# A change to a kernel

A Trainium2 kernel in raw Bass. Each change is traced through the code before it is run; then its result is given, and at the end why.

## The inputs

The reference program's inputs, by name, type and shape:

~~~text
x: float32 [4, 1024, 256]
ctx_1024: float32 [4, 77, 256]
mask_Bx1xSxS2_if1: int32 [4, 1, 1024, 77]
L0_attn_Wq: float32 [256, 256]
L0_attn_Wk: float32 [256, 256]
L0_attn_Wv: float32 [256, 256]
L0_attn_Wf1: float32 [256, 16]
L0_attn_Wf2: float32 [16, 256]
L0_attn_Wg: float32 [256, 16]
L0_attn_Wo1: float32 [256, 16]
L0_attn_Wo2: float32 [16, 256]
L0_attn_ln_w: float32 [256]
L0_attn_Wout: float32 [256, 256]
L0_xattn_Wq: float32 [256, 256]
L0_xattn_Wk: float32 [256, 256]
L0_xattn_Wv: float32 [256, 256]
L0_xattn_Wo: float32 [256, 256]
L0_xattn_bo: float32 [256]
L0_ffn_centroids: float32 [8, 256]
L0_ffn_routing_bias: float32 [8]
L0_ffn_Wfc_r: float32 [8, 1024, 256]
L0_ffn_Wproj_r: float32 [8, 256, 1024]
L0_ffn_Wfc_sh: float32 [2, 1024, 256]
L0_ffn_Wproj_sh: float32 [2, 256, 1024]
~~~

## The kernel

This version passes the check below. Parts that the changes do not touch are left out, as marked.

~~~python
from contextlib import ExitStack
import concourse.bass as bass
from concourse import mybir
F32 = mybir.dt.float32
I32 = mybir.dt.int32
ALU = mybir.AluOpType
ACT = mybir.ActivationFunctionType
AX = mybir.AxisListType
B, N, D = 4, 1024, 256
H, HD = 16, 16
SK = 77
NSH, NR, F = 2, 8, 1024
NE = NSH + NR
P = 128
KC = D // P
# ... lines 16 to 20 left out
CH = 2
NV = 2 * CH
NCH = 32
SB = CH * NCH
NSB = N // SB
R = P // SB
Q = P // NCH
# ... lines 28 to 37 left out
QK = 2
MAX_PASSES = W // P
LN_EPS = 1e-5
NORM_EPS = 1e-12
QSCALE = HD ** -0.5
MASKED = 1e30
MAX_ALL = 2 * W // P + NR - 1
REGION = MAX_ALL + 2
# ... lines 46 to 52 stand in the diff
LAY_KEPT = LAY + 2 * CH
KC_SLOTS = W_COL, K_COL, V_COL, E_COL, XK_COL = range(5)
EXPERTS = range(NE)
LATE = NE - 5
REST = NE - 2
# ... lines 58 to 60 left out
def decoder_layer(nc, x, xT, ctxT, mask, wkv, wqr, wf1, wf2, wg, wo1, wo2, ln_w, wout,
                  cqT, ckT, cvT, coT, cbo, centT, rbias, wfcT, wpT, out):
    with ExitStack() as ctx:
# ... lines 64 to 68 left out
        before, ones = sb("before", [P, P]), sb("ones", [P, P])
        head_mask = sb("head_mask", [P, 8])
        pair_mask = sb("pair_mask", [P, QK])
        neg_half, neg_one, ln_eps = sb("neg_half", [P, H]), sb("neg_one", [P, H]), sb("ln_eps", [P, B])
# ... lines 73 to 75 left out
        w_kv = sb("w_kv", [P, KC, 2 * D])
        w_q = sb("w_q", [P, KC, D])
        w_f1 = sb("w_f1", [P, KC, HD])
        low_rank = sb("low_rank", [4 * HD + 1, D])
        w_f2, w_o2, c_bo = low_rank[0:HD], low_rank[2 * HD:3 * HD], low_rank[4 * HD:4 * HD + 1]
        w_g = sb("w_g", [P, KC, H])
        w_o1 = sb("w_o1", [P, KC, HD])
        w_out = sb("w_out", [P, KC, D])
        lnw = sb("lnw", [P, KC])
        c_q = sb("c_q", [P, KC, D])
        c_o = sb("c_o", [P, KC, D])
        cent = sb("cent", [P, KC, 2, NR])
        r_bias = sb("r_bias", [1, B, 2, NR])
        keys = sb("keys", [P, KC, B, QK, SK])
        vals = sb("vals", [SK, B, H // 2, 3 * HD])
        pair_ones = sb("pair_ones", [SK, 3 * HD])
# ... lines 92 to 95 left out
        imask = sb("imask", [P, B, SK], I32)
        cap = sb("cap", [P, B, SK])
        probs = sb("probs", [P, B, H, SK])
        least = sb("least", [P, B, H])
        eT = sb("eT", [P, H, P])
# ... lines 101 to 134 left out
        xtp = sb("xtp", [P, KC, B, SB])
        xf1T = sb("xf1T", [HD, CH, P])
        graw = sb("graw", [P, CH, H])
        vec = sb("vec", [P, CH, 5, D])
        fbuf = sb("fbuf", [P, CH, D])
        qbuf = sb("qbuf", [P, CH, D])
        beta = sb("beta", [P, CH, H])
        zp = sb("zp", [P, CH, D])
        fk = vec[:, :, E_COL]
        tree = sb("tree", [P, CH, H, 8])
        hsum = sb("hsum", [P, 4, CH, H])
        dots = sb("dots", [P, 2, CH, H])
        coef = sb("coef", [P, CH, H, NV])
# ... lines 148 to 156 left out
        otm = sb("otm", [P, CH, H, 2, HV])
        ps = ctx.enter_context(nc.psum_tensor("ps", [P, 8, 512], F32))
        in_rows = [nc.dram_tensor(f"in_rows{i}", (REGION * P, D), F32, kind="Internal").ap() for i in range(2)]
        out_rows = [nc.dram_tensor(f"out_rows{i}", (REGION * P, D), F32, kind="Internal").ap() for i in range(2)]
        ACC, UP, STATE, A0, A1, PRE = 0, 2, 4, 5, 6, 7
        TURNED = UP, UP + 1, A0
        WEIGHED = A1, PRE
        KV = A0, A1
        LOW = {False: (PRE, ACC), True: (PRE, UP + 1)}
        QUERY = {False: ACC + 1, True: UP}
# ... lines 167 to 173 stand in the diff
         route, w_done, picked, pos_ps, bounds_done, bounds_seen_pe, bounds_seen_act, gx_ps, gx_sb, xo1_ps,
         xo1_sb, gate_ps, gate_sb, gated, wout_scaled, gT_ps, gT_sb, wout_ps, x_plus, sh_ps, sh_gelu,
# ... lines 176 to 182 stand in the diff
            gated wout_scaled gT_ps gT_sb wout_ps x_plus sh_ps sh_gelu expert_used0 expert_used1 acc_ps
            acc_sb warm rows_done scattered xg_in turn_ps xg_sb up_ps gelu_done y_ps y_sb y_stored
            y_complete gathered combined rows_zeroed""".split())
        expert_in, expert_used = (expert_in0, expert_in1), (expert_used0, expert_used1)
        ln_stats, ln_seen, ln_mv, ln_rstd, ln_out = ([sem(f"{what}{kind}") for kind in range(4)] for what in
# ... lines 188 to 202 left out
        def prep_before(sb_at):
            return sb_at and sb_at * PREP + max(sb_at - KEEP, 0) * (PREP_KEPT - PREP) - (PREP - PREP_FIRST)
# ... lines 205 to 218 left out
        def _(sp):
            def load_xt(sb_at):
                if later(sb_at):
                    sp.wait_ge(prep_b_ps, sb_at * CH)
                for c in range(KC):
                    sp.dma_start(xtp[:, c], xT_v[:, c, :, sb_at * SB:(sb_at + 1) * SB] if isinstance(sb_at, int)
                                 else xT_v[:, c, :, bass.ds(sb_at * SB, SB)]).then_inc(xt_in, 16)
            def load_expert(i):
                sp.dma_start(fc[:, i % 2], wfc_v[i]).then_inc(expert_in[i % 2], 16)
                sp.dma_start(pj[:, i % 2], wp_v[i]).then_inc(expert_in[i % 2], 16)
            def load_tile(m):
                sp.dma_start(xin[:, :, :], one(x, m).rearrange("m g b d -> g (m b) d")).then_inc(tile_in, 16)
                sp.dma_start(imask[:, :, :], one(mask, m).rearrange("m g b k -> g (m b) k")).then_inc(mask_in, 16)
            def next_tile(m):
                sp.wait_ge(ln_out[LN_1], m * B)
                sp.wait_ge(cap_done, m)
                load_tile(m)
            def next_expert(m, i):
                sp.wait_ge(expert_used[i % 2], m * (NE // 2) + (i // 2 + 1))
                load_expert((i + 2) % NE)
            def store_tile(m):
                sp.wait_ge(ln_out[LN_3], m * B + B)
                sp.dma_start(one(out, m).rearrange("m g b d -> g (m b) d"), y_out[:, :, :]).then_inc(out_stored, 16)
            def store_o(sb_at):
                sp.wait_ge(o_ready, sb_at - (KEEP - 1))
                for i in range(CH):
                    n = max(-(-(O_FIRST - sb_at * SB - i) // CH), 0)
                    at = sb_at % R * SB + i
                    for b in range(B):
                        sp.dma_start(o_rows[at + CH * n:at + CH * (NCH - 1) + 1:CH, b],
                                     otm[b * NCH + n:(b + 1) * NCH, i].rearrange("n h a v -> n (h a v)")).then_inc(o_stored, 16)
            def period(p, m=None, f=None, load=None, bound=False, ahead=R, stores=(None,) * R):
                def xt(j):
# ... lines 252 to 259 left out
                xt(0)
                if bound:
# ... lines 262 to 267 left out
                    xt(1)
# ... lines 269 to 285 left out
                xt(1)
# ... lines 287 to 289 left out
                    store_tile(f)
                for e in EXPERTS[1:4]:
                    used(m, e)
                outputs(1)
                used(m, 4)
# ... lines 295 to 310 stand in the diff
            sp.dma_start(r_bias[:, :, 1], row(rbias).unsqueeze(1).to_broadcast([1, B, NR])).then_inc(xattn_w_in, 16)
            sp.dma_start(lnw[:, :], ln_w.rearrange("(c p) -> p c", p=P), allow_slow_non_contiguous=True).then_inc(xattn_w_in, 16)
            load_expert(0)
            load_expert(1)
            sp.wait_ge(pool_const, 1)
            for dst in (*in_rows, *out_rows):
                sp.dma_start(dst.rearrange("(p r) d -> p r d", p=P), o_rows[:, 0:1].to_broadcast([P, REGION, D])
# ... lines 318 to 327 left out
            sp.wait_ge(out_stored, 16 * TILES + 1)
        @block.tensor
        def _(pe):
            mm = nc.tensor.matmul
            def prepare(sb_at, acc_busy=False):
                at = sb_at * CH
                low, query = LOW[acc_busy], QUERY[acc_busy]
                xt = [[xtp[:, c].rearrange("p b (n i) -> p i b n", i=CH)[:, i] for c in range(KC)] for i in range(CH)]
                pe.wait_ge(xt_in, sb_at * (16 * KC) + 16 * KC)
                if later(at):
                    pe.wait_ge(kv_sb, at)
                for i in range(CH):
                    for c in range(KC):
                        mm(ps[0:HD, low[i], 0:P], w_f1[:, c], xt[i][c], start=c == 0, stop=c == KC - 1)
                    for c in range(KC):
                        ins = mm(ps[:, low[i], P:P + H], xt[i][c], w_g[:, c], start=c == 0, stop=c == KC - 1)
                    ins.then_inc(prep_a_ps, 1)
                for i in range(CH):
                    for c in range(KC):
                        mm(ps[:, KV[i], :], xt[i][c], w_kv[:, c], start=c == 0, stop=c == KC - 1)
                    if isinstance(sb_at, int) and sb_at >= KEEP:
                        for c in range(KC):
                            mm(ps[:, query, i * D:(i + 1) * D], xt[i][c], w_q[:, c], start=c == 0, stop=c == KC - 1)
# ... lines 351 to 356 stand in the diff
                        i = nc.tensor.transpose(ps[:, A0 + c, b * P:(b + 1) * P], src[:, b, c * P:(c + 1) * P], ident[:, :])
                    i.then_inc(done, 1)
            def gate_rows(n):
                pe.wait_ge(tile_in, n * 16 + (FIRST_BOUND * 16 + 16))
                turn(xin, gx_ps)
                pe.wait_ge(gx_sb, n * 2 + 2)
                for c in range(KC):
                    i = mm(ps[2 * HD:3 * HD, A0, :], w_o1[:, c], xtf[:, c], start=c == 0, stop=c == KC - 1)
                i.then_inc(xo1_ps, 1)
                pe.wait_ge(xo1_sb, n + 1)
                for b in range(B):
                    i = mm(ps[:, A0 + b // 2, (b % 2) * D:(b % 2 + 1) * D], xo1T[:, b * P:(b + 1) * P], w_o2,
                           start=True, stop=True)
                i.then_inc(gate_ps, 1)
            def project_rows(n):
# ... lines 372 to 374 left out
                for b in range(B):
                    for c in range(KC):
                        i = mm(ps[:, A0 + b // 2, (b % 2) * D:(b % 2 + 1) * D], xtf[:, c, b * P:(b + 1) * P],
                               w_out[:, c], start=c == 0, stop=c == KC - 1)
                i.then_inc(wout_ps, 1)
            def queries(m):
# ... lines 381 to 383 left out
                for half in range(KC):
                    for c in range(KC):
                        i = mm(ps[:, A0 + half, :], c_q[:, c, half * P:(half + 1) * P], xtf[:, c],
# ... lines 387 to 389 left out
            def scores(m):
                for b in range(B):
                    for two in range(2):
                        if b:
                            pe.wait_ge(sc_sb, m * (2 * B) + (2 * b + two - 1))
                        for half in range(2):
                            for j in range(2):
                                rows = slice(QK * HD * (2 * two + j), QK * HD * (2 * two + j + 1))
                                i = mm(ps[:, (UP, A0)[two] + j, half * QK * SK:(half + 1) * QK * SK],
                                       qT[rows, half, b * P:(b + 1) * P], keys[rows, half, b].rearrange("p h k -> p (h k)"),
                                       start=True, stop=True, tile_position=(rows.start, 0))
                        i.then_inc(sc_ps, 1)
            def turn_weights(m, b):
                pe.wait_ge(exp_done, m * B + (b + 1))
                for q in range(H // QH):
                    nth = b * (H // QH) + q
                    if nth >= len(TURNED):
                        pe.wait_ge(eT_sb, m * (4 * B) + (nth - len(TURNED) + 1))
                    for h in range(QH):
                        i = nc.tensor.transpose(ps[0:SK, TURNED[nth % len(TURNED)], h * P:(h + 1) * P], probs[:, b, q * QH + h], ident[:, :])
                    i.then_inc(eT_ps, 1)
            def weigh_values(m, b):
# ... lines 412 to 414 left out
                for odd in range(2):
                    for c in range(KC):
                        for pair, bank, done in ((vals[:, b], WEIGHED[c], attT_ps), (pair_ones[:, :].unsqueeze(1).to_broadcast([SK, H // 2, 3 * HD]), ACC + c, spread_ps)):
# ... lines 418 to 421 left out
                            if b == B - 1 and odd:
                                i.then_inc(done, 1)
# ... lines 424 to 455 left out
            def shared(m, e, between=lambda: None, late=lambda: None):
# ... lines 457 to 460 left out
                def up(g):
                    pe.wait_ge(sh_gelu, m * (2 * FG) + (e * FG + g + 1))
                    for c in range(KC):
                        ins = mm(ps[:, UP + g % 2, :], fc[:, par, c, g * P:(g + 1) * P], x2T[:, c],
                                 start=c == 0, stop=c == KC - 1)
                    ins.then_inc(sh_ps, 1)
                def down(g, behind=lambda: None):
                    pe.wait_ge(sh_gelu, m * (2 * FG) + (e * FG + g + 3))
                    for b in range(B):
                        if b % 2 == 0:
                            behind()
                        ins = mm(ps[:, ACC + b // 2, (b % 2) * D:(b % 2 + 1) * D], hT[:, g % 4, b * P:(b + 1) * P], pj[:, par, g],
# ... lines 473 to 480 left out
                for g in range(4, FG):
                    ins = down(g, late)
                ins.then_inc(expert_used[par], 1)
# ... lines 484 to 541 left out
            def period(p, m=None, f=None, bound=False, preps=Q, upcoming=None, begun=False, begin=False):
# ... lines 543 to 545 left out
                def banks_read(q):
                    done = p * Q + (min(q, preps - 1) + CH + 1)
                    pe.wait_ge(kv_sb, min(done, NSB * CH) if isinstance(p, int) else done)
# ... lines 549 to 597 left out
                if m is not None:
# ... lines 599 to 601 left out
                    for e in own:
                        if begin and e == own[-1]:
                            pe.wait_ge(route, m * ROUTE + ROUTE)
                            pe.wait_ge(acc_sb, m * 2 + 3)
                            prepare((p + 1) * R + 1)
                        routed(m, e, *bounds_of[e])
                if m == LAST:
# ... lines 609 to 616 stand in the diff
                    i = mm(ps[:, UP + half, 0:B * SK], hT[:, 2, c * D + half * P:c * D + (half + 1) * P], hT[:, c, 0:B * SK],
                           start=c == 0, stop=c == KC - 1)
                i.then_inc(ctx_k_ps, 1)
            pe.wait_ge(kv_sb, CH)
            for b in range(B):
                for c in range(KC):
# ... lines 623 to 630 stand in the diff
                period(p, p, p - 1)
            period(4, 4, 3, begin=True)
            period(5, None, 4, upcoming=5, begun=True)
            period(6, 5, bound=True, upcoming=6, begin=True)
            period(7, 6, 5, bound=True, preps=CH, upcoming=7, begun=True)
            period(8, 7, 6, bound=True, preps=0)
        @block.scalar
        def _(act):
            fn = nc.scalar.activation
            def prepare(sb_at, acc_busy=False):
                at = sb_at * CH
                low, query = LOW[acc_busy], QUERY[acc_busy]
                for i in range(CH):
                    act.wait_ge(prep_a_ps, at + i + 1)
                    fn(xf1T[:, i], ps[0:HD, low[i], 0:P], ACT.Copy).then_inc(xf1_sb, 1)
                    fn(graw[:, i], ps[:, low[i], P:P + H], ACT.Copy).then_inc(xf1_sb, 1)
                act.wait_ge(xf1_sb, at * 2 + 2 * CH)
                if later(sb_at):
                    act.wait_ge(block_laid, laid_before(sb_at))
                fn(beta[:, :, :], graw[:, :, :], ACT.Sigmoid).then_inc(fq_sb, 1)
                for i in range(CH):
                    act.wait_ge(prep_b_ps, at + i + 1)
                    fn(fbuf[:, i], ps[:, low[i], D:2 * D], ACT.Sigmoid).then_inc(fq_sb, 1)
                if isinstance(sb_at, int) and sb_at >= KEEP:
# ... lines 655 to 660 stand in the diff
                    fn(dst[:, c], ps[:, A0 + c, :], ACT.Copy, scale=scale).then_inc(done, 1)
            def gate_rows(n):
                out_of_banks(xtf, gx_ps, gx_sb, n)
                act.wait_ge(xo1_ps, n + 1)
                fn(xo1T, ps[2 * HD:3 * HD, A0, :], ACT.Copy).then_inc(xo1_sb, 1)
                act.wait_ge(gate_ps, n + 1)
                fn(halves(gate[:, :, :]), ps[:, A0:A0 + 2, :], ACT.Sigmoid).then_inc(gate_sb, 1)
# ... lines 668 to 672 left out
            def scores(m):
                for b in range(B):
                    for two in range(2):
                        act.wait_ge(sc_ps, m * (2 * B) + (2 * b + two + 1))
                        first = (UP, A0)[two]
                        for half in range(2):
                            i = fn(probs[:, b, half * 8 + 4 * two:half * 8 + 4 * two + 4].rearrange("g (j q) k -> g j (q k)", j=2),
                                   ps[:, first:first + 2, half * QK * SK:(half + 1) * QK * SK], ACT.Copy)
                        i.then_inc(sc_sb, 1)
            def exponentials(m, b):
                if m in SHIFTED:
                    act.wait_ge(shifted, SHIFTED.index(m) * B + (b + 1))
                    fn(probs[:, b], probs[:, b], ACT.Exp, scale=-1.0).then_inc(exp_done, 1)
                    return
                act.wait_ge(min_done, m * B + (b + 1))
                for h in range(H):
                    i = fn(probs[:, b, h], probs[:, b, h], ACT.Exp, bias=least[:, b, h:h + 1], scale=-1.0)
                i.then_inc(exp_done, 1)
            def turn_weights(m, b):
                for q in range(H // QH):
                    nth = b * (H // QH) + q
                    act.wait_ge(eT_ps, m * (4 * B) + (nth + 1))
                    fn(eT[0:SK, q * QH:(q + 1) * QH].rearrange("k h g -> k (h g)"), ps[0:SK, TURNED[nth % len(TURNED)], :], ACT.Copy
                       ).then_inc(eT_sb, 1)
            def inverse_sums(m):
                for c in range(KC):
                    act.wait_ge(spread_ps, m * 2 + (c + 1))
                    fn(xtf[:, c], ps[:, ACC + c, :], ACT.Ln).then_inc(logged, 1)
                for c in range(KC):
                    act.wait_ge(logged, m * 2 + (c + 1))
                    fn(xtf[:, c], xtf[:, c], ACT.Exp, scale=-1.0).then_inc(spread_sb, 1)
            def router(m, between):
# ... lines 705 to 707 left out
                fn(rt[:, :, :].rearrange("g b e -> g (b e)"), ps[:, A0, 0:B * 2 * NR], ACT.Sigmoid).then_inc(rt_sb, 1)
            def weights(m):
                act.wait_ge(route, m * ROUTE + 14)
                fn(w_tok[:, m % 2, 0], rone[:, 4], ACT.Sigmoid).then_inc(w_done, 1)
                fn(w_tok[:, m % 2, 1], rone[:, 4], ACT.Sigmoid, scale=-1.0).then_inc(w_done, 1)
            def shared(m, e, between=lambda: None):
                for g in range(FG):
                    act.wait_ge(sh_ps, m * (2 * FG) + (e * FG + g + 1))
                    fn(hT[:, g % 4], ps[:, UP + g % 2, :], ACT.Gelu).then_inc(sh_gelu, 1)
# ... lines 717 to 726 left out
            def rows_turned(m, n):
                act.wait_ge(turn_ps, n)
                fn(xg[:, :, :].rearrange("p c n -> p (c n)"), ps[:, UP, 0:KC * P], ACT.Copy).then_inc(xg_sb, 1)
# ... lines 730 to 748 left out
            def routed(m, e, base, lo, hi):
                fn(tiny[:, :], tiny[:, :], ACT.Gelu).then_inc(warm, 1)
                with act.If(lo < hi), act.Fori(lo, hi) as n:
# ... lines 752 to 761 left out
                    fn(y[:, :], ps[:, UP + 1, 0:D], ACT.Copy).then_inc(y_sb, 1)
                    act.wait_ge(y_sb, n + 2)
                    act.dma_start(out_rows[m % 2][bass.ds(at * P, P)], y[:, :]).then_inc(y_stored, 16)
            def sums(m):
                act.wait_ge(acc_ps, m + 1)
                act.wait_ge(out_stored, m * 16 + 1)
                for a in range(2):
                    fn(halves(y_out[:, :, :])[:, a], ps[:, ACC + a, :], ACT.Copy).then_inc(acc_sb, 1)
# ... lines 770 to 777 left out
            def period(p, m=None, f=None, bound=False, preps=Q, upcoming=None, begun=False, begin=False):
                def prep(q):
                    if q < preps:
                        prepare(p * R + (q // CH + 1), bound and q > 0)
# ... lines 782 to 817 left out
                if m is not None:
                    own = EXPERTS[NSH:NE if m == LAST else REST if bound else LATE]
                    ahead = [None] * (len(own) - 1) + [lambda: prepare((p + 1) * R + 1)]
                    hi = routed_experts(m, own, ahead if begin else ())
                return hi
            act.sem_inc(sh_gelu, 2)
# ... lines 824 to 832 stand in the diff
            for p in range(1, FIRST_BOUND - 1):
                period(p, p, p - 1)
            period(4, 4, 3, begin=True)
            period(5, None, 4, upcoming=5, begun=True)
            period(6, 5, bound=True, upcoming=6, begin=True)
# ... lines 838 to 840 left out
        def _(pool):
# ... lines 842 to 864 left out
            def combine(m, part):
                wide = lambda a: a.unsqueeze(2).to_broadcast([P, B, D])
# ... lines 867 to 877 left out
            def centre(kind, m, src, dst):
                pool.wait_ge(ln_mv[kind], m * B + B)
                tt(dst[:, :], src[:, :], ln_of[kind][0][:, :, 0].unsqueeze(2).to_broadcast([P, B, D]), ALU.subtract).then_inc(ln_out[kind], B // 2)
            def scale(kind, m, dst):
                pool.wait_ge(ln_rstd[kind], m * 2 + 2)
                pool.wait_ge(ln_out[kind], m * B + B // 2)
                tt(dst[:, :], dst[:, :], ln_of[kind][1][:, :].unsqueeze(2).to_broadcast([P, B, D]), ALU.mult).then_inc(ln_out[kind], B // 2)
            def normalize(kind, m, src, dst):
# ... lines 886 to 893 left out
            def cap_scores(m, b):
                pool.wait_ge(cap_done, m + 1)
                pool.wait_ge(sc_sb, m * (2 * B) + (2 * b + 2))
                tt(probs[:, b], probs[:, b], cap[:, b].unsqueeze(1).to_broadcast([P, H, SK]), ALU.add).then_inc(capped, 1)
            def shift_scores(m, b):
                pool.wait_ge(min_done, m * B + (b + 1))
                tt(probs[:, b], probs[:, b], least[:, b].unsqueeze(2).to_broadcast([P, H, SK]), ALU.subtract).then_inc(shifted, 1)
            heads = lambda a: a.rearrange("p c (h d) -> p c h d", h=H)
            by_head = lambda a: a.unsqueeze(3).to_broadcast([P, a.shape[1], H, HD])
            def preparations(sb_at):
# ... lines 904 to 910 left out
                def k_square():
                    pool.wait_ge(kv_sb, sb_at * CH + CH)
# ... lines 913 to 954 left out
            def prepare(sb_at, i, op):
                if i:
                    pool.wait_ge(prep_pool, prep_before(sb_at) + i)
                op().then_inc(prep_pool, 1)
            def steps(sb_at, keep, following=True, jobs=(), late=False):
# ... lines 960 to 979 left out
                for c in range(NCH):
# ... lines 981 to 985 left out
                    if c >= first:
                        n, left = c - first, last - first
                        for i, op in ops[n * len(ops) // left:(n + 1) * len(ops) // left]:
                            prepare(sb_at + 1, i, op)
            consts = 0
            def const(ins):
                nonlocal consts
                consts += 1
                ins.then_inc(pool_set, 1)
            def ordered():
                pool.wait_ge(pool_set, consts)
            memset, select = nc.gpsimd.memset, nc.gpsimd.affine_select
            for dst, value in ((ident[:, :], 0.0), (twice[:, :], 0.0), (before[:, :], 1.0), (ones[:, :], 1.0), (head_mask[:, :], 1.0),
                               (lower[:, :, :], 1.0), (neg_half[:, :], -0.5), (neg_one[:, :], -1.0), (ln_eps[:, :], LN_EPS),
                               (o_rows[:, :, :], 0.0), (r_bias[:, :, 0], 0.0), (chosen[:, B], 0.0), (tiny[:, :], 0.0), (osum[:, :, :, :], 0.0), (coef[:, :, :, :], 0.0)):
                const(memset(dst, value))
            for dst, step, n, base in ((index8[:, :], 1, NR, -NR), (pass_at[:, :], P, MAX_PASSES, 0)):
                const(nc.gpsimd.iota(dst, pattern=[[step, n]], base=base, channel_multiplier=0,
# ... lines 1004 to 1012 left out
                         pattern=[[1, NR + 1], [-1, NR]], channel_multiplier=0))
            const(select(out=head_mask[:, :], in_=head_mask[:, :], compare_op=ALU.is_ge, fill=0.0, base=0, pattern=[[-HD, 8]],
                         channel_multiplier=1))
            ordered()
# ... lines 1017 to 1024 stand in the diff
                if bound:
                    jobs.append((at[LN_GATE], lambda: rsqrt(LN_GATE, m - FIRST_BOUND)))
                if m is not None:
                    if bound:
                        jobs += [(at[LN_1], lambda: rsqrt(LN_1, m)), (at[LN_2], lambda: rsqrt(LN_2, m))]
# ... lines 1030 to 1034 left out
                if f is not None:
                    jobs += [(at["gather"] + (i if bound or not keep else 2 * i), lambda i=i: gather(f, i)) for i in range(MOVES)]
                    jobs += [(at["combine"] + 2 * i, lambda i=i: combine(f, i)) for i in range(WEIGHTED)]
                    jobs += [(at[LN_3] + 1, lambda: rsqrt(LN_3, f)), (at[LN_3] + 2, lambda: centre(LN_3, f, y_out, y_out)),
                             (at[LN_3] + 4, lambda: scale(LN_3, f, y_out))]
# ... lines 1040 to 1068 left out
        def _(dve):
# ... lines 1070 to 1073 left out
            def layer_norm(t, at, kind, n, src, dst, ready=None):
                mv, rstd = ln_of[kind]
                if t == at:
                    if ready is not None:
                        dve.wait_ge(*ready)
                    for b in range(B):
                        nc.vector.bn_stats(stats[:, b], src[:, b]).then_inc(ln_stats[kind], 1)
# ... lines 1081 to 1089 left out
            def add_banks(t, at, dst, ready, done):
                for a in due(t, at, 2, 2):
                    dve.wait_ge(*ready)
                    tt(halves(dst)[:, a], ps[:, A0 + a, :], halves(dst)[:, a], ALU.add).then_inc(done, 1)
# ... lines 1094 to 1104 left out
            def minima(t, m, at):
                for b in range(B):
                    if t == at[b]:
                        if m >= FIRST_BOUND:
                            dve.wait_ge(cap_done, m + 1)
                            dve.wait_ge(sc_sb, m * (2 * B) + (2 * b + 2))
                            tt(probs[:, b], probs[:, b], cap[:, b].unsqueeze(1).to_broadcast([P, H, SK]), ALU.add).then_inc(capped, 1)
# ... lines 1112 to 1118 left out
            def routing(m, part):
# ... lines 1120 to 1125 left out
                def then(ins):
                    nonlocal n
                    n += 1
                    ins.then_inc(route, 1)
                def after():
                    dve.wait_ge(route, m * ROUTE + n)
# ... lines 1132 to 1154 left out
                if part == 4:
# ... lines 1156 to 1159 left out
                    then(tt(rbuf[:, 7], rbuf[:, 7], raw_s, ALU.mult))
                    after()
                    then(red(rone[:, 4], rbuf[:, 7], AX.X, ALU.add))
                if part == 5:
                    dve.wait_ge(pos_ps, m + 1)
                    total = count_ps[:, B * NR:B * NR + NR].unsqueeze(2).to_broadcast([P, NR, MAX_PASSES])
                    then(tt(over[:, :, :], total, pass_at[:, :].unsqueeze(1).to_broadcast([P, NR, MAX_PASSES]), ALU.is_gt))
                    after()
                    then(red(passes[:, :], over[:, :, :], AX.X, ALU.add))
                    after()
                    then(tt(lterm[:, :, :], lower[:, :, :], passes[:, :].unsqueeze(1).to_broadcast([P, NR + 1, NR]), ALU.mult))
                    after()
                    then(red(first_pass[:, :], lterm[:, :, :], AX.X, ALU.add))
                    after()
                    then(ts(first_row[:, :], first_pass[:, 0:NR], float(P), None, ALU.mult))
                    then(tt(edges[:, :], first_pass[0:1, :], pass_base[:, :].to_broadcast([1, NR + 1]), ALU.add))
                    after()
                    then(tt(rbuf[:, 0], count_ps[:, 0:B * NR].rearrange("g (b e) -> g b e", b=B),
                            first_row[:, :].unsqueeze(1).to_broadcast([P, B, NR]), ALU.add))
                    copy(bounds[:, :], edges[:, :]).then_inc(bounds_done, 1)
                    then(copy(pass_base[:, :], edges[:, NR:NR + 1]))
                if part == 6:
                    after()
                    then(tt(place[:, 0], first_hot, rbuf[:, 0], ALU.mult))
                    then(tt(place[:, 1], second_hot, rbuf[:, 0], ALU.mult))
                    after()
                    then(red(row_of[:, :, :], place[:, :, :, :], AX.X, ALU.add))
                    after()
                    copy(rows[:, m % 2], row_of[:, :, :]).then_inc(rows_done, 1)
                assert n == ROUTE_PARTS[part + 1]
            def attention_after(t, m, bound, at):
# ... lines 1191 to 1204 left out
                for part, lag in enumerate(ROUTE_LAGS):
# ... lines 1206 to 1209 left out
                    dve.wait_ge(combined, m * WEIGHTED + WEIGHTED)
                    layer_norm(0, 0, LN_3, m, y_out[:, :, :], None)
            def first_preparation():
                heads = lambda a: a.rearrange("p c (h d) -> p c h d", h=H)
# ... lines 1214 to 1220 stand in the diff
                    done += 1
                def after():
                    dve.wait_ge(prep_pool, done)
                def sums(dst):
                    after()
                    then(red(dst, heads(zp[:, :]), AX.X, ALU.add))
                def weighted(col, kind):
                    after()
                    then(tt(heads(zp[:, :]), vec[:, 1, col].rearrange("p (h d) -> p h d", h=H).unsqueeze(1).to_broadcast([P, CH, H, HD]),
# ... lines 1230 to 1241 stand in the diff
                then(tt(zp[:, :], fk[:, :], k, ALU.mult))
                then(tt(heads(w), heads(fk[:, :]), by_head(hsum[:, 3]), ALU.mult))
                sums(hsum[:, 2])
                then(tt(vec[:, 1, XK_COL], vec[:, 1, K_COL], fbuf[:, 0], ALU.mult))
                after()
                then(tt(hsum[:, 2], hsum[:, 2], hsum[:, 3], ALU.mult))
                after()
                then(tt(heads(zp[:, :]), heads(k), by_head(hsum[:, 2]), ALU.mult))
                after()
                then(tt(zp[:, :], zp[:, :], fk[:, :], ALU.add))
                after()
                then(tt(heads(e), heads(zp[:, :]), by_head(hsum[:, 3]), ALU.mult))
                for kind, col in enumerate((K_COL, E_COL)):
                    after()
                    then(tt(zp[:, :], z, by_step(vec[:, 1, col]), ALU.mult))
                    sums(dots[:, kind])
                then(tt(z, z, by_step(fbuf[:, 1]), ALU.mult))
                weighted(W_COL, 0)
# ... lines 1260 to 1265 stand in the diff
                def across(dst, src):
                    wide = src.unsqueeze(3).to_broadcast([P, src.shape[1], H, 2])
                    nc.vector.transpose(dst.rearrange("p n d -> p d n"), wide).then_inc(block_laid, 1)
                def by_d(src):
                    return src.rearrange("p (h d) -> p d h", h=H)
                dve.wait_ge(prep_pool, prep_before(sb_at + 1))
                for i in range(CH):
                    nc.vector.transpose(vrec[:, :, i].rearrange("p n v -> p v n"), vec[:, i, V_COL].rearrange("p (g v) -> p v g", v=HV)).then_inc(block_laid, 1)
                across(rec_g[:, :, :], by_d(fbuf[:, CH - 1]))
                for i in range(CH):
                    for kind in range(2):
                        across(rec_in[:, :, 2 * i + kind], by_d(vec[:, i, (XK_COL, E_COL)[kind]]))
                for i in range(CH):
                    for kind in range(2):
                        across(rec_out[:, :, :, 2 * i + kind], by_d(vec[:, i, (W_COL, K_COL)[kind]]))
# ... lines 1281 to 1286 left out
            def output_terms(sb_at, c, state):
                if pair_of(sb_at, c) > 1:
                    dve.wait_ge(o_sums, pair_of(sb_at, c) - 1)
                tt(oprod[:, c % (2 * PAIR)], state.unsqueeze(1).to_broadcast([P, CH, HV, EH]),
                   rec_q[:, c].unsqueeze(2).to_broadcast([P, CH, HV, EH]), ALU.mult).then_inc(o_terms, 1)
            def steps(sb_at, keep, after=lambda t: None):
                base = sb_at * (NCH * STEP) + 2
                dve.wait_ge(block_laid, laid_before(sb_at + 1))
                def place_v(c):
                    red(prod[:, :, :, :, HD].rearrange("p r (i k) v -> p k (r i) v", k=2)[:, 1],
                        vrec[:, c:c + PLACED].rearrange("p r i v -> p (r i) v").unsqueeze(3), AX.X, ALU.add).then_inc(v_placed, 1)
                place_v(0)
                for c in range(NCH):
                    at = base + c * STEP
                    old, new = (c - 1) % RING, c % RING
                    for h in range(2):
                        cols = slice(h * HC, (h + 1) * HC)
                        dve.wait_ge(step_done, at + (h - 1))
                        tt(prod[:, c % PLACED, :, cols, 0:HD],
                           SE[:, old, cols, 0:HD].unsqueeze(1).to_broadcast([P, NV, HC, HD]),
                           rec_in[:, c].unsqueeze(2).to_broadcast([P, NV, HC, HD]), ALU.mult).then_inc(step_done, 1)
# ... lines 1308 to 1314 left out
                    tt(terms[:, :, :, NV], SE[:, old, :, 0:HD],
                       rec_g[:, c].unsqueeze(1).to_broadcast([P, HV, HD]), ALU.mult).then_inc(decayed, 1)
                    for h in range(2):
                        cols = slice(h * HC, (h + 1) * HC)
                        dve.wait_ge(step_done, at + (3 + h))
                        tt(terms[:, cols, :, 0:NV],
                           SE[:, old, cols, HD:EH].unsqueeze(2).to_broadcast([P, HC, HD, NV]),
                           rec_out[:, c].unsqueeze(1).to_broadcast([P, HC, HD, NV]), ALU.mult).then_inc(step_done, 1)
# ... lines 1323 to 1333 left out
                    for i in range(CH):
                        after(c * CH + i)
            def last_outputs(sb_at):
# ... lines 1337 to 1339 left out
                for i in range(CH):
                    ins = nc.vector.transpose(otm[:, i].rearrange("p h a v -> p v (h a)"), osum[:, :, i].rearrange("p n v -> p v n"))
                ins.then_inc(o_ready, 1)
            def period(p, m=None, f=None, bound=False, keep=False):
                at = FREE_AT if not bound else BOUND_AT if f is None else LATER_AT
                def after(t):
                    if m is not None:
                        attention_after(t, m, bound, at)
                    if f is not None:
                        last_stats(t, f, at[LN_3])
                for j in range(R):
                    sb_at = p * R + j
                    kept = keep and sb_at >= KEEP
                    steps(sb_at, kept, lambda t: after(j * SB + t))
# ... lines 1354 to 1358 left out
                nc.vector.memset(SE[:, RING - 1, h * HC:(h + 1) * HC, 0:HD], 0.0).then_inc(step_done, 1)
            nc.vector.memset(prod[:, :, :, :, HD:HD + 2], 0.0).then_inc(dve_const, 1)
            nc.vector.memset(vals[:, :, :, :], 0.0).then_inc(dve_const, 1)
            nc.vector.memset(pass_base[:, :], 0.0).then_inc(dve_const, 1)
            for i in range(3):
# ... lines 1364 to 1381 stand in the diff
            for p in range(1, FIRST_BOUND - 1):
                period(p, p, p - 1)
            period(4, 4, 3)
            period(5, None, 4, keep=True)
            period(6, 5, bound=True, keep=True)
# ... lines 1387 to 1396 left out
def kernel(x, ctx_1024, mask_Bx1xSxS2_if1, L0_attn_Wq, L0_attn_Wk, L0_attn_Wv, L0_attn_Wf1, L0_attn_Wf2, L0_attn_Wg,
# ... lines 1398 to 1407 left out
    arrays = dict(
        x=tiled(x), xT=t(x), ctxT=t(ctx_1024), mask=tiled(mask),
        wkv=np.concatenate([np.asarray(L0_attn_Wk), np.asarray(L0_attn_Wv)], 1), wqr=L0_attn_Wq, wf1=L0_attn_Wf1,
        wf2=L0_attn_Wf2, wg=L0_attn_Wg, wo1=L0_attn_Wo1, wo2=L0_attn_Wo2, ln_w=L0_attn_ln_w, wout=L0_attn_Wout,
        cqT=t(L0_xattn_Wq), ckT=t(L0_xattn_Wk), cvT=t(L0_xattn_Wv), coT=t(L0_xattn_Wo), cbo=L0_xattn_bo,
        centT=t(L0_ffn_centroids), rbias=L0_ffn_routing_bias,
# ... lines 1414 to 1423 left out
~~~

## The check

Each version is built for the chip and then run in the instruction-level simulator with its race detector on. The run must end, and the outputs must be finite and agree with the reference within bounds. A version can fail by a data race, a semaphore race, a deadlock, NaN or inf, wrong values, a read of memory that it has not written, or a refusal by the build. The simulator fills memory that was never written with NaN and refuses most reads of bytes that still belong to an earlier tile.

## Change 1, to the kernel above

~~~diff
--- before.py
+++ after.py
@@ -46,7 +46,7 @@
 MOVES = 2 * B
 WEIGHTED = 4
 PREP, PREP_KEPT = 42, 58
-PREP_NORMS, PREP_FIRST = 10, 33
+PREP_FIRST = 27
 PREP_FROM, PREP_FROM_KEPT, PREP_FROM_SECOND, PREP_DONE_KEPT = 13, 5, 4, 29
 PREP_FROM_LATE, PREP_DONE_LATE = 10, 31
 LAY = CH + 2 * NV + 1
@@ -167,7 +167,7 @@
         SE = ps[:, STATE, 0:RING * HV * EH].rearrange("p (r v e) -> p r v e", r=RING, v=HV)
         count_ps = ps[:, PRE, P + H + H:P + H + H + (B + 1) * NR]
         (attn_w_in, xattn_w_in, ctx_in, xt_in, expert_in0, expert_in1, tile_in, mask_in, o_stored, out_stored,
-         pool_set, pool_const, dve_const, ctx_k_ps, ctx_v_ps, ctx_done, prep_a_ps, prep_b_ps, xf1_sb, fq_sb,
+         pool_set, pool_const, dve_const, ctx_k_ps, ctx_v_ps, ctx_done, first_ps, first_k, first_root, prep_a_ps, prep_b_ps, xf1_sb, fq_sb,
          kv_sb, sum_seen, prep_pool, block_laid, v_placed, step_done, decayed, o_terms, o_tree, o_sums, o_ready,
          cap_done, x1T_ps, x1T_sb, q_ps, q_sb, sc_ps, sc_sb, capped, min_done, shifted, exp_done, eT_ps,
          eT_sb, attT_ps, spread_ps, logged, spread_sb, attT_sb, wo_ps, resid, x2T_ps, doubled, x2T_sb, rt_ps, rt_sb,
@@ -176,7 +176,7 @@
          expert_used0, expert_used1, acc_ps, acc_sb, warm, rows_done, scattered, xg_in, turn_ps, xg_sb, up_ps,
          gelu_done, y_ps, y_sb, y_stored, y_complete, gathered, combined, rows_zeroed) = map(sem, """
             attn_w_in xattn_w_in ctx_in xt_in expert_in0 expert_in1 tile_in mask_in o_stored out_stored
-            pool_set pool_const dve_const ctx_k_ps ctx_v_ps ctx_done prep_a_ps prep_b_ps xf1_sb fq_sb kv_sb
+            pool_set pool_const dve_const ctx_k_ps ctx_v_ps ctx_done first_ps first_k first_root prep_a_ps prep_b_ps xf1_sb fq_sb kv_sb
             sum_seen prep_pool block_laid v_placed step_done decayed o_terms o_tree o_sums o_ready cap_done x1T_ps x1T_sb q_ps q_sb sc_ps sc_sb capped min_done shifted exp_done eT_ps eT_sb
             attT_ps spread_ps logged spread_sb attT_sb wo_ps resid x2T_ps doubled x2T_sb rt_ps rt_sb route w_done picked
             pos_ps bounds_done bounds_seen_pe bounds_seen_act gx_ps gx_sb xo1_ps xo1_sb gate_ps gate_sb
@@ -295,16 +295,17 @@
             sp.sem_inc(o_stored, 1)
             sp.sem_inc(out_stored, 1)
             load_xt(0)
-            for dst, src in ((w_f1, wf1), (w_g, wg), (w_kv, wkv), (w_q, wqr)):
+            for dst, src in ((w_kv, wkv), (w_f1, wf1), (w_g, wg)):
                 sp.dma_start(dst[:, :, :], chunked(src)).then_inc(attn_w_in, 16)
             sp.dma_start(w_f2, wf2).then_inc(attn_w_in, 16)
             for b in range(B):
                 sp.dma_start(hT[:, 0:KC, b * SK:(b + 1) * SK], chunked(ctxT[b])).then_inc(ctx_in, 16)
             sp.dma_start(hT[:, 2].rearrange("p (c n) -> p c n", c=KC), chunked(ckT)).then_inc(ctx_in, 16)
             sp.dma_start(hT[:, 3].rearrange("p (c n) -> p c n", c=KC), chunked(cvT)).then_inc(ctx_in, 16)
+            sp.wait_ge(first_ps, 2)
             load_xt(1)
             load_tile(0)
-            for dst, src in ((c_q[:, :, :], cqT), (c_o[:, :, :], coT), (cent[:, :, 0], centT), (cent[:, :, 1], centT), (w_o1[:, :, :], wo1), (w_out[:, :, :], wout)):
+            for dst, src in ((c_q[:, :, :], cqT), (c_o[:, :, :], coT), (cent[:, :, 0], centT), (cent[:, :, 1], centT), (w_o1[:, :, :], wo1), (w_out[:, :, :], wout), (w_q[:, :, :], wqr)):
                 sp.dma_start(dst, chunked(src)).then_inc(xattn_w_in, 16)
             sp.dma_start(w_o2, wo2).then_inc(xattn_w_in, 16)
             sp.dma_start(c_bo, row(cbo)).then_inc(xattn_w_in, 16)
@@ -351,6 +352,27 @@
                 for i in range(CH):
                     pe.wait_ge(xf1_sb, (at + i) * 2 + 2)
                     mm(ps[:, low[i], D:2 * D], xf1T[:, i], w_f2, start=True, stop=True).then_inc(prep_b_ps, 1)
+            def prepare_first():
+                low = LOW[False]
+                xt = [[xtp[:, c].rearrange("p b (n i) -> p i b n", i=CH)[:, i] for c in range(KC)] for i in range(CH)]
+                def keys_or_values(half):
+                    for i in range(CH):
+                        for c in range(KC):
+                            ins = mm(ps[:, KV[half], i * D:(i + 1) * D], xt[i][c], w_kv[:, c, half * D:(half + 1) * D],
+                                     start=c == 0, stop=c == KC - 1)
+                    ins.then_inc(first_ps, 1)
+                pe.wait_ge(xt_in, 16 * KC)
+                for i in range(CH):
+                    for c in range(KC):
+                        mm(ps[0:HD, low[i], 0:P], w_f1[:, c], xt[i][c], start=c == 0, stop=c == KC - 1)
+                    for c in range(KC):
+                        ins = mm(ps[:, low[i], P:P + H], xt[i][c], w_g[:, c], start=c == 0, stop=c == KC - 1)
+                    ins.then_inc(prep_a_ps, 1)
+                keys_or_values(0)
+                for i in range(CH):
+                    pe.wait_ge(xf1_sb, i * 2 + 2)
+                    mm(ps[:, low[i], D:2 * D], xf1T[:, i], w_f2, start=True, stop=True).then_inc(prep_b_ps, 1)
+                keys_or_values(1)
             def turn(src, done):
                 for c in range(KC):
                     for b in range(B):
@@ -609,8 +631,8 @@
                     drained(m, bounds_of[NE - 1][1])
             pe.sem_inc(y_ps, 1)
             pe.wait_ge(pool_const, 1)
-            pe.wait_ge(attn_w_in, 5 * 16)
-            prepare(0)
+            pe.wait_ge(attn_w_in, 4 * 16)
+            prepare_first()
             pe.wait_ge(ctx_in, 6 * 16)
             for half in range(KC):
                 for c in range(KC):
@@ -623,8 +645,8 @@
                     i = mm(ps[0:SK, ACC + b // 2, (b % 2) * D:(b % 2 + 1) * D], hT[:, c, b * SK:(b + 1) * SK],
                            hT[:, 3, c * D:(c + 1) * D], start=c == 0, stop=c == KC - 1)
                 i.then_inc(ctx_v_ps, 1)
-            pe.wait_ge(xattn_w_in, 10 * 16)
-            pe.wait_ge(ctx_done, KC + 2 * B)
+            pe.wait_ge(xattn_w_in, 11 * 16)
+            pe.wait_ge(ctx_done, KC * QK + 2 * B)
             period(0, 0)
             pe.wait_ge(wout_scaled, KC)
             for p in range(1, FIRST_BOUND - 1):
@@ -655,6 +677,36 @@
                     fn(qbuf[:, :, :].rearrange("p i d -> p (i d)"), ps[:, query, 0:CH * D], ACT.Silu).then_inc(fq_sb, 1)
                 for i in range(CH):
                     fn(vec[:, i, K_COL:V_COL + 1].rearrange("p c d -> p (c d)"), ps[:, KV[i], :], ACT.Silu).then_inc(kv_sb, 1)
+            def prepare_first():
+                low, k, v = LOW[False], vec[:, :, K_COL], vec[:, :, V_COL]
+                for i in range(CH):
+                    act.wait_ge(prep_a_ps, i + 1)
+                    fn(xf1T[:, i], ps[0:HD, low[i], 0:P], ACT.Copy).then_inc(xf1_sb, 1)
+                    fn(graw[:, i], ps[:, low[i], P:P + H], ACT.Copy).then_inc(xf1_sb, 1)
+                act.wait_ge(first_ps, 1)
+                fn(k, ps[:, KV[0], :].rearrange("p (i d) -> p i d", i=CH), ACT.Silu).then_inc(first_k, 1)
+                act.wait_ge(prep_pool, 3)
+                fn(hsum[:, 1], hsum[:, 0], ACT.Sqrt).then_inc(first_root, 1)
+                act.wait_ge(xf1_sb, 2 * CH)
+                fn(beta[:, :, :], graw[:, :, :], ACT.Sigmoid).then_inc(fq_sb, 1)
+                for i in range(CH):
+                    act.wait_ge(prep_b_ps, i + 1)
+                    fn(fbuf[:, i], ps[:, low[i], D:2 * D], ACT.Sigmoid).then_inc(fq_sb, 1)
+                act.wait_ge(first_ps, 2)
+                fn(v, ps[:, KV[1], :].rearrange("p (i d) -> p i d", i=CH), ACT.Silu).then_inc(kv_sb, CH)
+            def context():
+                act.wait_ge(dve_const, 7)
+                for c in range(KC):
+                    act.wait_ge(ctx_k_ps, c + 1)
+                    for j in range(QK):
+                        fn(keys[:, c, :, j], ps[:, UP + c, 0:B * SK].rearrange("p (b k) -> p b k", b=B), ACT.Copy,
+                           scale=pair_mask[:, j:j + 1]).then_inc(ctx_done, 1)
+                for b in range(B):
+                    act.wait_ge(ctx_v_ps, b // 2 * 2 + 2)
+                    for odd in range(2):
+                        fn(vals[:, b, :, 2 * odd * HD:(2 * odd + 1) * HD],
+                           ps[0:SK, ACC + b // 2, (b % 2) * D:(b % 2 + 1) * D].rearrange("k (h o d) -> k o h d", o=2, d=HD)[:, odd],
+                           ACT.Copy).then_inc(ctx_done, 1)
             def out_of_banks(dst, ready, done, m, scale=1.0):
                 for c in range(KC):
                     act.wait_ge(ready, m * 2 + (c + 1))
@@ -824,9 +876,10 @@
             act.sem_inc(acc_sb, 1)
             act.sem_inc(y_sb, 1)
             act.sem_inc(y_stored, 1)
-            prepare(0)
+            prepare_first()
+            context()
             act.wait_ge(pool_const, 1)
-            act.wait_ge(xattn_w_in, 10 * 16)
+            act.wait_ge(xattn_w_in, 11 * 16)
             for c in range(KC):
                 fn(w_out[:, c], w_out[:, c], ACT.Copy, scale=lnw[:, c:c + 1]).then_inc(wout_scaled, 1)
             period(0, 0)
@@ -1017,8 +1070,6 @@
             select(out=head_mask[:, :], in_=head_mask[:, :], compare_op=ALU.is_ge, fill=0.0, base=HD - 1, pattern=[[HD, 8]],
                    channel_multiplier=-1).then_inc(pool_const, 1)
             pool.wait_ge(pool_set, consts)
-            for i, op in enumerate(preparations(0)[:PREP_NORMS]):
-                prepare(0, i, op)
             def period(p, m=None, f=None, bound=False, keep=False):
                 at = FREE_AT if not bound else BOUND_AT if f is None else LATER_AT
                 jobs = []
@@ -1214,7 +1265,7 @@
                 by_head = lambda a: a.unsqueeze(3).to_broadcast([P, a.shape[1], H, HD])
                 by_step = lambda a: a.unsqueeze(1).to_broadcast([P, CH, D])
                 k, w, e, z = vec[:, :, K_COL], vec[:, :, W_COL], vec[:, :, E_COL], vec[:, 0, W_COL:K_COL + 1]
-                done = PREP_NORMS
+                done = 0
                 def then(ins):
                     nonlocal done
                     ins.then_inc(prep_pool, 1)
@@ -1230,12 +1281,19 @@
                             by_head(dots[:, kind]), ALU.mult))
                     after()
                     then(tt(z, z, zp[:, :], ALU.add))
+                dve.wait_ge(first_k, 1)
+                then(tt(zp[:, :], k, k, ALU.mult))
+                sums(hsum[:, 0])
                 after()
-                dve.wait_ge(fq_sb, CH + 1)
+                then(nc.vector.tensor_scalar(hsum[:, 0], hsum[:, 0], NORM_EPS * NORM_EPS, None, ALU.max))
+                dve.wait_ge(first_root, 1)
+                then(nc.vector.reciprocal(hsum[:, 1], hsum[:, 1]))
+                after()
                 then(tt(heads(vec[:, 0:1, XK_COL]), heads(vec[:, 0:1, K_COL]), by_head(hsum[:, 1, 0:1]), ALU.mult))
-                then(tt(hsum[:, 3], beta[:, :], neg_one[:, :].unsqueeze(1).to_broadcast([P, CH, H]), ALU.mult))
                 after()
                 then(tt(heads(k), heads(k), by_head(hsum[:, 1]), ALU.mult))
+                dve.wait_ge(fq_sb, CH + 1)
+                then(tt(hsum[:, 3], beta[:, :], neg_one[:, :].unsqueeze(1).to_broadcast([P, CH, H]), ALU.mult))
                 after()
                 then(tt(fk[:, :], fbuf[:, :], k, ALU.mult))
                 after()
@@ -1260,6 +1318,7 @@
                 weighted(K_COL, 1)
                 then(tt(vec[:, 1, E_COL], vec[:, 1, E_COL], fbuf[:, 0], ALU.mult))
                 then(tt(fbuf[:, 1], fbuf[:, 1], fbuf[:, 0], ALU.mult))
+                dve.wait_ge(kv_sb, CH)
                 assert done == PREP_FIRST, done
             def lay_out(sb_at):
                 kept = isinstance(sb_at, int) and sb_at >= KEEP
@@ -1364,18 +1423,6 @@
                 nc.vector.memset(pair_ones[:, i * HD:(i + 1) * HD], float(i != 1)).then_inc(dve_const, 1)
             dve.wait_ge(pool_const, 1)
             red(pair_mask[:, :], head_mask[:, :].rearrange("p (g j) -> p j g", j=QK), AX.X, ALU.add).then_inc(dve_const, 1)
-            dve.wait_ge(dve_const, 7)
-            for c in range(KC):
-                dve.wait_ge(ctx_k_ps, c + 1)
-                tt(keys[:, c], ps[:, UP + c, 0:B * SK].rearrange("p (b k) -> p b k", b=B).unsqueeze(2).to_broadcast([P, B, QK, SK]),
-                   pair_mask[:, :].unsqueeze(1).unsqueeze(3).to_broadcast([P, B, QK, SK]), ALU.mult).then_inc(ctx_done, 1)
-            for b in range(B):
-                dve.wait_ge(ctx_v_ps, b // 2 * 2 + 2)
-                for odd in range(2):
-                    nc.vector.tensor_copy(
-                        vals[:, b, :, 2 * odd * HD:(2 * odd + 1) * HD],
-                        ps[0:SK, ACC + b // 2, (b % 2) * D:(b % 2 + 1) * D].rearrange("k (h o d) -> k o h d", o=2, d=HD)[:, odd]
-                    ).then_inc(ctx_done, 1)
             first_preparation()
             lay_out(0)
             period(0, 0)
~~~

### Trace

1. Hunks, in order.
- Constants: `PREP_NORMS` goes, `PREP_FIRST` 33 to 27.
- Semaphore tuple and name string: `first_ps first_k first_root` added after `ctx_done` in both.
- SP: load order changes; `w_q` moves from `attn_w_in` to `xattn_w_in`; `wait_ge(first_ps, 2)` precedes `load_xt(1)`.
- PE: `prepare_first` (banks PRE 7, ACC 0, KV 5 and 6); waits become 4*16, 11*16 and `KC * QK + 2 * B`.
- ACT: `prepare_first` and `context` (reads banks 2, 3, 0, 1; writes `keys`, `vals`).
- Pool: `preparations(0)[:PREP_NORMS]` goes.
- DVE: norm computed in `first_preparation`, final `kv_sb` wait; context block and `dve_const` wait go.

2. DMA counts. `attn_w_in`: w_kv, w_f1, w_g, w_f2 make four, so 64 is the full count. `xattn_w_in`: seven tensors in the loop, then w_o2, c_bo, r_bias, lnw, making 11, so 176 is full. The PE reads `w_q` only in `prepare` for `sb_at >= KEEP`, inside periods behind `pe.wait_ge(xattn_w_in, 11 * 16)`. Both new wait values are full counts, so no partial increment can satisfy them.

3. Can `load_xt(1)` overwrite `xtp` too early? The values matmuls now follow the `prep_b_ps` ones, so `prep_b_ps >= 2` would no longer cover them. `sp.wait_ge(first_ps, 2)` does: the second increment sits on the last matmul of `keys_or_values(1)`, and the Trainium skill's TensorE page says matmuls complete in program order. Does this wait form a cycle? The PE needs pool_const, 64 on `attn_w_in`, `xt_in` 32 and `xf1_sb` 4. SP issued those loads before its wait, Pool raises pool_const alone, and ACT makes the four copies after `prep_a_ps`. No cycle.

4. PE banks. Half 0 writes bank 5: i=0 columns 0:256, i=1 columns 256:512, with weights 0:256, which are Wk by the `np.concatenate`. Half 1 writes bank 6 with Wv. The i=1 start clears bits of the bank, not data, and group i=0 is finished. ACT reads bank 5 after `first_ps` 1 while the PE may write banks 7, 0, 6. Banks 7 and 0 are rewritten at D:2D only after `xf1_sb` i*2+2, both ACT reads of that bank. The context V matmuls into banks 0 and 1 follow `pe.wait_ge(kv_sb, CH)`, and that increment follows both `fbuf` reads on ACT, a strict FIFO. No bank is shared at the same time.

5. ACT first preparation. K: output `vec[:, :, K_COL]` is [128,2,256], input [128,2,256]. Then `wait_ge(prep_pool, 3)`, Sqrt from `hsum[:, 0]` to `hsum[:, 1]`. The DVE increments are: square 1, sum 2, max 3, with `first_k` as the only earlier need from ACT. The DVE then waits `first_root` 1 and takes the reciprocal, 4. No cycle: the DVE's first three steps need nothing that ACT produces after `first_k`. `fq_sb` reaches 3 (beta, two fbuf), matching `CH + 1`. V gives `kv_sb` 2 at once, the total the two old instructions gave.

6. DVE count. XK 5, k scaled 6, hsum3 7, fk 8, zp 9, w 10, sum 11, XK second 12, hsum2 13, zp 14, zp+fk 15, e 16, the kind loop four to 20, z 21, two `weighted` of two each to 25, E 26, fbuf 27. This equals `PREP_FIRST`. `prep_before(1)` = 42 - 15 = 27, so `lay_out(0)` and Pool's later steps align.

7. DVE hazards. XK reads K and hsum1 after count 4; K is overwritten after count 5. `fk` reads K, fbuf after count 7 and `fq_sb` 3. zp is rewritten only behind an `after()` wait that covers its sum. Values: 1/sqrt(max(sum, 1e-24)), finite at a zero sum. Nothing in the sequence reads V (`z` spans slots W and K of step 0), and `lay_out` reads V after `dve.wait_ge(kv_sb, CH)`. Reduce shape: [128,2,16,16] to [128,2,16].

8. Removed DVE block. Its waits were `dve_const` 7, `ctx_k_ps` and `ctx_v_ps`. Does anything still order the `prod`, `pass_base` and `pair_ones` memsets before use? On the DVE, the first `after()` waits for an instruction later in the same FIFO, so `place_v` comes after the prod memset completed. For the PE's `pair_ones`, ACT waits `dve_const` 7 (1+1+1+3+1) before raising `ctx_done`, so the order passes through. The `vals` memset precedes ACT's writes by the same wait, as does `pair_mask`.

9. ACT `context`. Keys: [128,4,77] in and out, scale `pair_mask[:, j:j+1]` is [128,1]; c=0,1 with j=0,1 gives four increments. Vals: [77,8,16] into slots 0:16 and 32:48; eight increments. Total 12 = KC*QK + 2B = 4 + 8. b=0 waits `ctx_v_ps` 2 and reads bank 0 while the PE may write bank 1; b=2 waits 4. Bank UP is read while the PE writes UP+1 or ACC. `vals` gaps stay zero. Could ACT wait on the PE in a ring? The PE's context needs `kv_sb` 2, already raised before `context()`. Closed.

10. Pool. Without the ten norm steps it also drops a wait for first-block keys. Can its first increment of `prep_pool` for block 1 mix with the DVE's? `k_square` waits `kv_sb` 4; ACT reaches 4 only after `block_laid` for block 0, which the DVE raises after its 27 steps. That separates Pool and the DVE as writers of `prep_pool`, `hsum` and `zp`, provided `k_square` is the first operation; the list order is left out.

11. `sum_seen` has no visible increment or wait. Whether the removed Pool steps raised it, with a cumulative wait in block 1, lies in left-out lines. No printed line shows such use, so it remains unresolved rather than a finding. The same holds for unseen waits on `ctx_done` or `xattn_w_in`.

12. Constants and names. Neck and tail uses of `PREP_NORMS` in print are both gone. The three names occupy the same positions in tuple and string. `neg_one` is set before pool_const, which the DVE awaits. `tensor_scalar` max, `reciprocal` and Sqrt work in SBUF on fp32; the Copy reads of PSUM are ACT reads into SBUF. Each is permitted.

13. Weighing. No printed line yields a fault. The riskiest new access is ACT writing `vals`, which the DVE initialised, and `keys`, both of which the PE reads, closed by `act.wait_ge(dve_const, 7)` and `pe.wait_ge(ctx_done, KC * QK + 2 * B)`. The main residual danger is a hang through hidden cumulative `sum_seen` counting. The forecast is a pass.

Verdict before the run: it passes the check (chance of passing: 74 in 100).

### Result

The version passed the check. It also gave the right result on a Trainium2 chip.

## Why change 1 passed

A near version failed with a data race:

~~~text
PsumBankConflict: PSUM bank conflict (core 0): Activation READ(ps) and the earlier PE WRITE(ps) both use PSUM bank 5, partitions 0-31, and nothing orders them: the earlier instruction is PE instruction #16 and engine Activation is only synchronized with PE instructions through #10.
Prior Instruction I-489 :  PE Matmult out=[dt.float32@ps_set+2816:[[4096, 128], [1, 256]]] in=[dt.float32@w_kv_set+768:[[1024, 128], [1, 256]], dt.float32@xtp_set+256:[[512, 128], [2, 128]]] start_tensor_calc=False stop_tensor_calc=True tile_size=(128, 128) tile_position=(0, 0)  update:S[first_ps]++1
[cut]
~~~

From that version to this one (the hunks that bear on the fault; 2 others are left out):

~~~diff
--- before.py
+++ after.py
@@ -358,7 +359,7 @@
                     for i in range(CH):
                         for c in range(KC):
-                            ins = mm(ps[:, KV[i], half * D:(half + 1) * D], xt[i][c], w_kv[:, c, half * D:(half + 1) * D],
+                            ins = mm(ps[:, KV[half], i * D:(i + 1) * D], xt[i][c], w_kv[:, c, half * D:(half + 1) * D],
                                      start=c == 0, stop=c == KC - 1)
-                        ins.then_inc(first_ps, 1)
+                    ins.then_inc(first_ps, 1)
                 pe.wait_ge(xt_in, 16 * KC)
                 for i in range(CH):
@@ -678,12 +679,11 @@
                     fn(vec[:, i, K_COL:V_COL + 1].rearrange("p c d -> p (c d)"), ps[:, KV[i], :], ACT.Silu).then_inc(kv_sb, 1)
             def prepare_first():
-                low = LOW[False]
+                low, k, v = LOW[False], vec[:, :, K_COL], vec[:, :, V_COL]
                 for i in range(CH):
                     act.wait_ge(prep_a_ps, i + 1)
                     fn(xf1T[:, i], ps[0:HD, low[i], 0:P], ACT.Copy).then_inc(xf1_sb, 1)
                     fn(graw[:, i], ps[:, low[i], P:P + H], ACT.Copy).then_inc(xf1_sb, 1)
-                for i in range(CH):
-                    act.wait_ge(first_ps, i + 1)
-                    fn(vec[:, i, K_COL], ps[:, KV[i], 0:D], ACT.Silu).then_inc(first_k, 1)
+                act.wait_ge(first_ps, 1)
+                fn(k, ps[:, KV[0], :].rearrange("p (i d) -> p i d", i=CH), ACT.Silu).then_inc(first_k, 1)
                 act.wait_ge(prep_pool, 3)
                 fn(hsum[:, 1], hsum[:, 0], ACT.Sqrt).then_inc(first_root, 1)
@@ -693,7 +693,6 @@
                     act.wait_ge(prep_b_ps, i + 1)
                     fn(fbuf[:, i], ps[:, low[i], D:2 * D], ACT.Sigmoid).then_inc(fq_sb, 1)
-                for i in range(CH):
-                    act.wait_ge(first_ps, CH + i + 1)
-                    fn(vec[:, i, V_COL], ps[:, KV[i], D:2 * D], ACT.Silu).then_inc(kv_sb, 1)
+                act.wait_ge(first_ps, 2)
+                fn(v, ps[:, KV[1], :].rearrange("p (i d) -> p i d", i=CH), ACT.Silu).then_inc(kv_sb, CH)
             def context():
                 act.wait_ge(dve_const, 7)
~~~

The easiest place to break is PSUM during `prepare_first`. ACT reads the keys while PE has the values still to write, and no PE wait separates the two. What keeps it right is `mm(ps[:, KV[half], i * D:(i + 1) * D], ...)`: both steps' keys lie in bank 5 and both steps' values in bank 6, so PE never returns to the bank being read.

The near version wrote `ps[:, KV[i], half * D:(half + 1) * D]`. The message's output offset 2816 is 5*512 + 256, bank 5 from column 256, and `w_kv_set+768` is the values half at c=1. Eight matmuls for f1 and gates plus two for the first keys make #10. Two more keys, two `w_f2` and two values make #16. The unnamed read is therefore likely the key Silu of `ps[:, KV[0], 0:D]`, released by `first_ps` at 1. Its columns differ from the write's, but the bank does not.

The deciding rule is in the message and on the Trainium skill's PSUM page alike: two engines must be ordered by bank and quadrant, not by address. That page also reports a hardware error for such overlaps; no chip run of the near version is shown. The one-instruction Silu reads and the waits of 1 and 2 on `first_ps` follow the new layout.

The trace in hindsight. The forecast was right. Step 4 decided it: half 0 fills bank 5 for both i, half 1 fills bank 6, and banks 7 and 0 are rewritten only after ACT's copies. Recounted: 27 DVE increments, 7 on `dve_const`, 12 on `ctx_done`, and full counts of 64 and 176 for the loads. Step 10 rested on the left-out operation list, and its `block_laid` order on the unprinted `later` and `laid_before`. Step 11 left `sum_seen` open. The result settles that no hang arises there, and that no unseen wait on `ctx_done` or `xattn_w_in` stops the run. Step 13 named `vals` and `keys` as the riskiest access rather than the bank split that the near version broke.

To carry over. When one matmul group is split so that another engine may read the first part early, check that the later part goes to a different PSUM bank (or quadrant) or waits for that read, since with nothing to order them disjoint columns of one bank and quadrant still conflict.
